# A change to a kernel

A Trainium2 kernel in raw Bass. Each change is traced through the code before it is run; then its result is given, and at the end why.

## The inputs

From the reference program:

~~~python
kernel_name = 'mk_flamingo_gated_d1_seqx_r2_5c27f4'
~~~

The reference program's inputs, by name, type and shape:

~~~text
x: float32 [32, 512, 512]
ctx_1024: float32 [32, 512, 512]
g_xattn: float32 [1]
g_ffn: float32 [1]
L0_xattn_igate_w: float32 [8, 1536]
L0_xattn_igate_b: float32 [8]
L0_xattn_fgate_w: float32 [8, 1536]
L0_xattn_fgate_b: float32 [8]
L0_xattn_out_w: float32 [512]
L0_ffn_Wr: float32 [512, 8]
L0_ffn_br: float32 [8]
L0_ffn_W_up: float32 [4, 512, 1365]
L0_ffn_b_up: float32 [4, 1365]
L0_ffn_W_down: float32 [8, 1365, 512]
L0_ffn_b_down: float32 [8, 512]
~~~

## The kernel

This version passes the check below. Parts that the changes do not touch are left out, as marked.

~~~python
import numpy as np
import concourse.bass as bass
from concourse import mybir
from concourse.alu_op_type import AluOpType as ALU
from contextlib import ExitStack
# ... lines 6 to 11 stand in the diff
AX = mybir.AxisListType
P = 128
E_DIM = 512
TILES = 4
SEQ = TILES * P
HEADS = 8
DH = E_DIM // HEADS
PAIRS = HEADS // 2
CH = E_DIM // P
VW = DH + 1
NEXP = 8
FDIM = int(E_DIM * 4 * (2.0 / 3.0))
FCH = -(-FDIM // P)
FLAST = FDIM - (FCH - 1) * P
# ... lines 26 to 28 left out
QD = 32
# ... lines 30 to 32 left out
XBUF = 5
VBUF = 2
CRING = 3
class Line:
    def __init__(self, sem):
        self.sem, self.n = sem, 0
    def inc(self, instruction, by=1):
        instruction.then_inc(self.sem, by)
        self.n += by
        return self.n
class Chain:
    def __init__(self, eng, sem):
        self.eng, self.line = eng, Line(sem)
    def __call__(self, instruction):
        self.eng.wait_ge(self.line.sem, self.line.inc(instruction))
def spread(ap, axis, n):
    ap = ap.unsqueeze(axis)
    return ap.to_broadcast([n if i == axis else s for i, s in enumerate(ap.shape)])
def newton_rsqrt(step, eng, y, v, t):
    step(eng.scalar_tensor_tensor(out=t, in0=v, scalar=-0.5, in1=y, op0=ALU.mult, op1=ALU.mult))
    step(eng.tensor_tensor(t, t, y, ALU.mult))
    step(eng.scalar_tensor_tensor(out=y, in0=t, scalar=1.5, in1=y, op0=ALU.add, op1=ALU.mult))
def attention(nc, io, NB, dram, sm_all, tg, consts):
# ... lines 56 to 59 left out
    ident, identb, ones = consts["ident"], consts["identb"], consts["ones"]
    with ExitStack() as ctx:
        def sb(name, shape, dt=FP32):
            return ctx.enter_context(nc.sbuf_tensor(name, shape, dt))
        def pb(name, shape, dt=FP32):
            return ctx.enter_context(nc.psum_tensor(name, shape, dt))
        def sem(name):
            return ctx.enter_context(nc.semaphore(name))
# ... lines 68 to 75 left out
        C = sb("C", [P, CRING * 2, SEQ])
        qw = sb("qw", [P, 2, SEQ - P])
        uv = sb("uv", [P, TILES - 1, HEADS, VW])
        S = sb("S", [P, TILES - 1, PAIRS, VW])
# ... lines 80 to 83 left out
        low = sb("low", [P, P]); cs = sb("cs", [P, P]); rise = sb("rise", [P, P]); fall = sb("fall", [P, P])
        wt = sb("wt", [P, P]); nr = sb("nr", [P, P])
        ends = sb("ends", [P, 2, TILES]); prior = sb("prior", [P, 2, TILES]); steps = sb("steps", [P, 2, HEADS])
# ... lines 87 to 101 left out
        EX = pb("EX", [P, 2, SEQ])
        QK = pb("QK", [P, 2, SEQ])
        A = pb("A", [P, 2, TILES, P])
# ... lines 105 to 107 left out
        s = {n: sem("a_" + n) for n in names}
        s_xl = [sem(f"a_xl{i}") for i in range(XBUF)]
        s_xst = [sem(f"a_xst{i}") for i in range(XBUF)]
        s_cd = [sem(f"a_cd{i}") for i in range(VBUF)]
        s_rows, s_probs = sem("a_rows"), sem("a_probs")
# ... lines 113 to 124 left out
        number, bank, freed, ahead, counts, latest = {}, {}, {}, {}, {"act": 0, "dve": 0}, {}
# ... lines 126 to 163 left out
        with nc.Block() as block:
# ... lines 165 to 253 left out
                    pool.wait_ge(tg["sem"], tg["ready"])
# ... lines 255 to 449 left out
                pe.wait_ge(consts["sem"], consts["ready"])
# ... lines 451 to 542 left out
                def product(b, p):
                    g = PAIRS * b + p
                    pe.wait_ge(s["cc"], 2 * g + 2)
                    if p == 0:
                        wait_taken(pe, "st", b, TILES - 2)
                    wait_taken(pe, "qw", b, p)
                    if g:
                        pe.wait_ge(s["an"], g)
                    for j in range(TILES):
                        for par in range(2):
                            for a in range(2):
                                r = slice(DH * a, DH * a + DH)
                                mm = pe.matmul(A[r, par, j, 0:VW], C[:, 2 * (g % CRING) + par, j * P + DH * a:j * P + DH * a + DH],
                                               vc[:, b % 2, j, 2 * p + par, :], start=(j == 0), stop=(j == 0), skip_group_check=True)
                    for j in range(1, TILES):
                        for par in range(2):
                            r = slice(DH * par, DH * par + DH)
                            mm = pe.matmul(A[:, par, j, 0:VW], qw[r, g % 2, (j - 1) * P:j * P], S[r, j - 1, p, :],
                                           start=False, stop=True, skip_group_check=True)
                    mm.then_inc(s["af"], 1)
# ... lines 563 to 633 left out
            def _(dve):
# ... lines 635 to 751 left out
                def gate_peaks(b):
# ... lines 753 to 762 left out
                    for j in range(TILES):
                        rows = slice(QD * j, QD * j + QD)
                        ins = dve.scalar_tensor_tensor(out=peaks[rows, b % 2, j * P:(j + 1) * P], in0=run[rows, :], scalar=incoming[rows, :],
                                                       in1=held[rows, 0, :].bitcast(FP32), op0=ALU.max, op1=ALU.subtract)
                    ins.then_inc(s["xm"], 1)
                def inner_factors(b):
# ... lines 769 to 771 left out
                    for j in range(1, TILES):
                        rows = slice(QD * j, QD * j + QD)
                        dve.tensor_tensor(inner[rows, b % 2, (j - 1) * P:j * P], t[rows, 0:P], held[rows, 1, :].bitcast(FP32), ALU.subtract)
                    dve.tensor_tensor(steps[:, :, :].rearrange("p j h -> p (j h)"), spot[:, :, :].rearrange("p j h -> p (j h)"),
                                      t[:, P - 1:P].to_broadcast([P, 2 * HEADS]), ALU.mult).then_inc(s["td"], 1)
                for i in range(NB + 5):
                    b1, b2, b3, b4, b5 = i - 1, i - 2, i - 3, i - 4, i - 5
# ... lines 779 to 834 left out
class Weights:
    def __init__(self, nc, io, ctx):
        def sb(name, shape, dt):
            return ctx.enter_context(nc.sbuf_tensor(name, shape, dt))
        self.io = io
        self.up = [sb("up_hi", [P, CH, FDIM], FP32R), sb("up_lo", [P, CH, FDIM], FP32R)]
        self.down = [sb("down_hi", [P, FCH, E_DIM], FP32R), sb("down_lo", [P, FCH, E_DIM], FP32R)]
        self.second = sb("down_2nd", [P, E_DIM], FP32R)
        self.raw = sb("w_raw", [P, 2, FDIM + 1], FP32)
        self.loaded = [ctx.enter_context(nc.semaphore(f"w_loaded{n}")) for n in range(2)]
        self.hi_done = ctx.enter_context(nc.semaphore("w_hi_done"))
        self.lo_done = ctx.enter_context(nc.semaphore("w_lo_done"))
        self.laid = ctx.enter_context(nc.semaphore("w_laid"))
        self.pieces = weight_pieces()
    def parts(self, m):
        kind, e, a, b = self.pieces[m]
# ... lines 851 to 859 left out
        for c in range(a, b):
            rows = P if c < FCH - 1 else FLAST
# ... lines 862 to 866 left out
    def load(self, eng, m):
        if m >= 2:
            eng.wait_ge(self.lo_done, m - 1)
        for src, raw, _, _ in self.parts(m):
            eng.dma_start(raw, src).then_inc(self.loaded[m % 2], 16)
    def hi(self, act, m):
        act.wait_ge(*self.due(m))
        for _, raw, hi, _ in self.parts(m):
            ins = act.activation(hi, raw, ACT.Copy)
        ins.then_inc(self.hi_done, 1)
    def lo(self, eng, m):
        eng.wait_ge(self.hi_done, m + 1)
        for _, raw, hi, lo in self.parts(m):
            ins = eng.tensor_tensor(lo, raw, hi.bitcast(FP32), ALU.subtract)
        ins.then_inc(self.lo_done, 1)
    def lay(self, eng, e):
        eng.wait_ge(self.lo_done, self.upto("down", e))
        hi, lo, second = (w.bitcast(FP32) for w in (self.down[0][:, FCH - 1, :], self.down[1][:, FCH - 1, :], self.second[:, :]))
        eng.dma_start(hi[FLAST:P, :], lo[0:SPARE, :]).then_inc(self.laid, 16)
        eng.dma_start(second[0:FLAST, :], hi[0:FLAST, :]).then_inc(self.laid, 16)
# ... lines 887 to 1070 stand in the diff
            return ctx.enter_context(nc.sbuf_tensor(name, shape, dt))
        def sem(name):
            return ctx.enter_context(nc.semaphore("e_" + name))
        xg = sb("xg", [P, 4, XW])
        xT = [sb("xT_hi", [P, CH, BLK], FP32R), sb("xT_lo", [P, CH, BLK], FP32R)]
        mid = [sb("mid_hi", [P, FCH, BLK], FP32R), sb("mid_lo", [P, FCH, BLK], FP32R)]
        z = sb("z", [P, 2, BLK])
        y = sb("y", [P, 4, E_DIM])
# ... lines 1079 to 1092 stand in the diff
            return P if f < FCH - 1 else FLAST
        first_down = weights.upto("down", 0)
        def down_pieces(n):
            e = n // BPE
            return [] if n % BPE or e == 0 else list(range(weights.upto("down", e) - (FCH + 1) // 2, weights.upto("down", e)))
# ... lines 1098 to 1111 stand in the diff
                        sp.wait_ge(s["y"], 4 * BPE * (e - 1))
                    sp.dma_start(bdn[:, e % 2, :], io["bdown"][e].partition_broadcast(P)).then_inc(s_bd[e % 2], 16)
                    while e + 1 < NEXP and m < weights.upto("down", e + 1):
                        weights.load(sp, m)
# ... lines 1116 to 1140 stand in the diff
                    for t in range(4):
                        m = 4 * n + t
                        pool.wait_ge(s["y"], m + 1)
# ... lines 1144 to 1153 stand in the diff
            def _(act):
# ... lines 1155 to 1163 stand in the diff
                    for at, f in enumerate(order):
                        k, r = FCH * n + at, rows_of(f)
                        act.wait_ge(s["up"], k + 1)
                        if k >= 2:
                            act.wait_ge(s["mid"], k - 1)
                        act.activation(z[0:r, k % 2, :], UP[k % 3][0:r, :], ACT.Silu, bias=bup[0:r, e // 2, f:f + 1]).then_inc(s["z"], 1)
                        if more:
                            weights.hi(act, more.pop(0))
                        if at == 1:
                            act.wait_ge(s["hi"], FCH * n + 1)
                            last = [m_[:, FCH - 1, :].bitcast(FP32) for m_ in mid]
                            act.dma_start(last[0][FLAST:P, :], last[0][0:SPARE, :]).then_inc(s["laid"], 16)
                            act.dma_start(last[1][FLAST:LAID, :], last[0][SPARE:FLAST, :]).then_inc(s["laid"], 16)
                        if at == FCH - 3 and n and n % BPE == 0:
                            weights.lay(act, e)
                    more = up_pieces(n)
                    for t in range(4):
                        if n + 1 < NBLK:
                            turn_hi(n + 1, t)
                        if more:
                            weights.hi(act, more.pop(0))
            @block.tensor
            def _(pe):
                def turn(n, c):
                    k = CH * n + c
                    if c == 0:
                        pe.wait_ge(s["rows"], 64 * (n + 1))
                    if k >= 2:
                        pe.wait_ge(s["tlo"], k - 1)
# ... lines 1193 to 1198 stand in the diff
                    e = n // BPE
                    if n % BPE == 0:
                        pe.wait_ge(weights.lo_done, weights.upto("up", e))
                    pe.wait_ge(s["tlo"], CH * (n + 1))
                    for at, f in enumerate(order):
                        k, r = FCH * n + at, rows_of(f)
                        if k >= 3:
                            pe.wait_ge(s["z"], k - 2)
                        first = True
                        for c in range(CH):
                            for wa, xa in ((0, 0), (0, 1), (1, 0)):
                                mm = pe.matmul(UP[k % 3][0:r, :], weights.up[wa][:, c, f * P:f * P + r], xT[xa][:, c, :],
                                               start=first, stop=(c == CH - 1 and wa == 1))
                                first = False
                        mm.then_inc(s["up"], 1)
                    if n % BPE == 0:
                        pe.wait_ge(weights.lo_done, weights.upto("down", e))
                    for t in range(4):
# ... lines 1217 to 1221 left out
                        first = True
                        for f in range(FCH):
# ... lines 1224 to 1226 left out
                            if f < FCH - 1:
                                parts = [(mid[ma][:, f, tt], weights.down[wa][:, f, :]) for ma, wa in ((0, 0), (0, 1), (1, 0))]
                            else:
                                parts = [(mid[0][:, f, tt], weights.down[0][:, f, :]),
                                         (mid[1][0:LAID, f, tt], weights.second[0:LAID, :])]
                                if t == 0:
                                    pe.wait_ge(s["laid"], 32 * (n + 1))
                                    pe.wait_ge(weights.laid, 48 * (e + 1))
# ... lines 1235 to 1240 stand in the diff
                def turn_lo(n, c):
                    k = CH * n + c
                    dve.wait_ge(s["thi"], k + 1)
                    dve.tensor_tensor(xT[1][:, c, :], T[c % 2][:, :], xT[0][:, c, :].bitcast(FP32), ALU.subtract).then_inc(s["tlo"], 1)
                def gate(n):
# ... lines 1246 to 1251 stand in the diff
                for n in range(NBLK):
                    e = n // BPE
                    more = down_pieces(n)
                    for at, f in enumerate(order):
                        k, r = FCH * n + at, rows_of(f)
                        dve.wait_ge(s["z"], k + 1)
                        dve.tensor_copy(mid[0][0:r, f, :], z[0:r, k % 2, :]).then_inc(s["hi"], 1)
                        dve.wait_ge(s["hi"], k + 1)
                        dve.tensor_tensor(mid[1][0:r, f, :], z[0:r, k % 2, :], mid[0][0:r, f, :].bitcast(FP32), ALU.subtract)\
                            .then_inc(s["mid"], 1)
                        if more:
                            weights.lo(dve, more.pop(0))
                    more = up_pieces(n)
                    if n % BPE == 0:
                        dve.wait_ge(s_bd[e % 2], 16 * (e // 2 + 1))
                    for t in range(4):
                        if n + 1 < NBLK:
                            if t == 0:
                                gate(n + 1)
# ... lines 1271 to 1276 stand in the diff
                            dve.wait_ge(s_sc[t], 16 * n)
                        dve.tensor_tensor(y[:, t, :], DN[m % 2][:, :], bdn[:, e % 2, :], ALU.add).then_inc(s["yp"], 1)
                        dve.wait_ge(s["yp"], m + 1)
                        dve.tensor_scalar(y[:, t, :], y[:, t, :], gs[:, n % 2, t:t + 1], None, ALU.mult).then_inc(s["y"], 1)
def program(nc, x, ctx_, g_x, g_f, igw, igb, fgw, fgb, outw, Wr, br, Wup, bup, Wdown, bdown, out):
    NB = x.shape[0]
    NTOK = NB * SEQ
    K = NTOK // NEXP
    io = dict(x=x, ctx=ctx_, igw=igw, igb=igb, fgw=fgw, fgb=fgb, outw=outw, Wr=Wr, br=br,
# ... lines 1286 to 1304 stand in the diff
                step = Chain(pool, s_con)
                step(pool.memset(ident[:, :], 0.0))
                step(pool.memset(ones[:, :], 1.0))
# ... lines 1308 to 1333 stand in the diff
    import concourse.bacc as bacc
    from concourse.bass_utils import run_bass_kernel_spmd
    nc = bacc.Bacc("TRN2", target_bir_lowering=False, num_devices=1)
    arrays, args = {}, []
    for name in _INS:
        a = np.ascontiguousarray(inputs[name])
        arrays[f"in_{name}"] = a
        args.append(nc.dram_tensor(f"in_{name}", a.shape, mybir.dt.from_np(a.dtype), kind="ExternalInput").ap())
    shape = inputs["x"].shape
# ... lines 1343 to 1346 left out
~~~

## The check

Each version is built for the chip and then run in the instruction-level simulator with its race detector on. The run must end, and the outputs must be finite and agree with the reference within bounds. A version can fail by a data race, a semaphore race, a deadlock, NaN or inf, wrong values, a read of memory that it has not written, or a refusal by the build. The simulator fills memory that was never written with NaN and refuses most reads of bytes that still belong to an earlier tile.

## Change 1, to the kernel above

~~~diff
--- before.py
+++ after.py
@@ -6,6 +6,8 @@
 FP32 = mybir.dt.float32
 FP32R = mybir.dt.float32r
 BF16 = mybir.dt.bfloat16
+FP16 = mybir.dt.float16
+U16 = mybir.dt.uint16
 I32 = mybir.dt.int32
 U32 = mybir.dt.uint32
 ACT = mybir.ActivationFunctionType
@@ -887,184 +889,160 @@
         eng.dma_start(second[FLAST:LAID, :], lo[SPARE:FLAST, :]).then_inc(self.laid, 16)
     def upto(self, kind, e):
         return max(m for m, p in enumerate(self.pieces) if p[0] == kind and p[1] <= e) + 1
-def choose(nc, dram, sm_all, slots, weights, consts, NTOK, K):
-    GROUP = P // NEXP
-    SPAN = NTOK // GROUP
-    NT = NTOK // P
-    STEPS = (SPAN - 1).bit_length()
-    VALID = 1 << STEPS
+class Select:
     TOP_BIT = 29
     LOWER = 16
-    U16 = mybir.dt.uint16
-    I16, FP16 = mybir.dt.int16, mybir.dt.float16
-    KC = K // P
-    ident = consts["ident"]
-    with ExitStack() as ctx:
+    HUGE = float(1 << 40)
+    def __init__(self, nc, ctx, sm_all, slots, ident, K):
         def sb(name, shape, dt=FP32):
-            return ctx.enter_context(nc.sbuf_tensor(name, shape, dt))
-        def sem(name):
-            return ctx.enter_context(nc.semaphore("c_" + name))
-        turned = sb("turned", [NT, NEXP, P])
-        V = sb("V", [P, SPAN])
-        hit = sb("hit", [P, SPAN], FP16)
-        over = sb("over", [P, SPAN]); same = sb("same", [P, SPAN]); rank = sb("rank", [P, SPAN])
-        place = sb("place", [P, SPAN])
-        ent = [sb("ent0", [P, SPAN], I16), sb("ent1", [P, SPAN], I16)]
-        moving = sb("moving", [P, SPAN], I16); moved = sb("moved", [P, SPAN], I16)
-        ids = sb("ids", [P, SPAN], I32)
-        count = sb("count", [P, 1], FP16); low = [sb("low0", [P, 1]), sb("low1", [P, 1])]
-        cand = sb("cand", [P, 1]); bit = sb("bit", [P, 1]); low32 = sb("low32", [P, 2], I32)
-        upper = sb("upper", [P, SPAN], I16)
-        lower = sb("lower", [P, SPAN], U16); beyond = sb("beyond", [P, SPAN], U16); key = sb("key", [P, SPAN], U16)
-        same_groups = sb("same_groups", [P, P], FP16)
-        groups32 = sb("groups32", [P, P]); before = sb("before", [P, P])
-        tot = sb("tot", [P, 1]); need = sb("need", [P, 1]); offs = sb("offs", [P, 1]); nq = sb("nq", [P, 1]); wide = sb("wide", [P, P])
-        base = sb("base", [P, P]); jump = sb("jump", [P, P])
-        slot = sb("slot", [P, KC]); home = sb("home", [P, NEXP, KC])
-        begun = sb("begun", [P, NEXP, KC, GROUP]); skip = sb("skip", [P, NEXP, KC, GROUP])
-        pst = ctx.enter_context(nc.psum_tensor("c_pst", [NT, NEXP, P], FP32))
-        pc = ctx.enter_context(nc.psum_tensor("c_pc", [P, 512], FP32))
-        s = {n: sem(n) for n in "turn out saved V pool cnt sum dve tie mm wide bases jump lower list done".split()}
-        halves = V[:, :].bitcast(U16)
-        with nc.Block() as block:
-            @block.sync
-            def _(sp):
-                for m in range(2):
-                    weights.load(sp, m)
-                sp.wait_ge(s["out"], 1)
-                sp.dma_start(dram["gates"].rearrange("e (t p) -> t e p", p=P), turned[:, :, :]).then_inc(s["saved"], 16)
-                sp.wait_ge(s["saved"], 16)
-                sp.dma_start(V[:, :], dram["gates"].rearrange("e (q n) -> (e q) n", q=GROUP)).then_inc(s["V"], 16)
-                for m in range(2, weights.upto("down", 0)):
-                    weights.load(sp, m)
-                sp.wait_ge(s["done"], 1)
-                sp.dma_start(dram["list"].rearrange("(g n) o -> g (n o)", g=P), ids[:, :]).then_inc(s["list"], 16)
-                sp.wait_ge(s["list"], 16)
-            @block.scalar
-            def _(act):
-                first = weights.upto("down", 0)
-                weights.hi(act, 0)
-                weights.hi(act, 1)
-                act.wait_ge(s["V"], 16)
-                act.activation(lower[:, :], halves[:, 0:2 * SPAN:2], ACT.Copy).then_inc(s["lower"], 1)
-                for m in range(2, first):
-                    weights.hi(act, m)
-                weights.lay(act, 0)
-                act.preload_act_table_set("silu_and_others")
-            @block.gpsimd
-            def _(pool):
-                step = Chain(pool, s["pool"])
-                g3 = groups32[:, :].rearrange("k (a b) -> k a b", b=GROUP)
-                step(pool.memset(groups32[:, :], 1.0))
-                step(pool.affine_select(out=g3, in_=g3, compare_op=ALU.is_ge, fill=0.0, base=0,
-                                        pattern=[[-GROUP, NEXP], [0, GROUP]], channel_multiplier=1))
-                step(pool.affine_select(out=g3, in_=g3, compare_op=ALU.is_ge, fill=0.0, base=GROUP - 1,
-                                        pattern=[[GROUP, NEXP], [0, GROUP]], channel_multiplier=-1))
-                step(pool.affine_select(out=before[:, :], in_=groups32[:, :], compare_op=ALU.is_gt, fill=0.0, base=0,
-                                        pattern=[[1, P]], channel_multiplier=-1))
-                step(pool.tensor_copy(same_groups[:, :], groups32[:, :]))
-                step(pool.iota(place[:, :], pattern=[[1, SPAN]], base=0, channel_multiplier=0, allow_small_or_imprecise_dtypes=True))
-                step(pool.iota(slot[:, :], pattern=[[P, KC]], base=0, channel_multiplier=1, allow_small_or_imprecise_dtypes=True))
-                step(pool.iota(home[:, :, :], pattern=[[NTOK, NEXP], [P, KC]], base=0, channel_multiplier=1, allow_small_or_imprecise_dtypes=True))
-                for m in range(weights.upto("down", 0)):
-                    weights.lo(pool, m)
-                pool.wait_ge(s["jump"], 1)
-                b3 = base[:, :].rearrange("p (e q) -> p e q", e=NEXP)
-                j3 = jump[:, :].rearrange("p (e q) -> p e q", e=NEXP)
-                for e in range(NEXP):
-                    ins = pool.tensor_tensor(begun[:, e, :, :], spread(b3[:, e, :], 1, KC), spread(slot[:, :], 2, GROUP), ALU.subtract)
-                step(ins)
-                step(pool.tensor_scalar(begun[:, :, :, :], begun[:, :, :, :], 0.0, None, ALU.is_le))
-                for e in range(NEXP):
-                    ins = pool.tensor_tensor(skip[:, e, :, 0:GROUP - 1], begun[:, e, :, 1:GROUP], spread(j3[:, e, 0:GROUP - 1], 1, KC), ALU.mult)
-                step(ins)
-                step(pool.memset(skip[:, :, :, GROUP - 1:GROUP], 0.0))
-                w = GROUP
-                while w > 1:
-                    w //= 2
-                    step(pool.tensor_tensor(skip[:, :, :, 0:w], skip[:, :, :, 0:w], skip[:, :, :, w:2 * w], ALU.add))
-                step(pool.tensor_tensor(home[:, :, :], skip[:, :, :, 0], home[:, :, :], ALU.add))
-                step(pool.tensor_copy(slots[:, :].rearrange("p (e t) -> p e t", e=NEXP), home[:, :, :]))
-            @block.tensor
-            def _(pe):
-                for e in range(NEXP):
-                    mm = pe.transpose(pst[:, e, :], sm_all[:, :, e], ident[:, :])
-                mm.then_inc(s["turn"], 1)
-                pe.wait_ge(s["pool"], 5)
-                for n in range(TOP_BIT + 1):
-                    pe.wait_ge(s["cnt"], n + 1)
-                    pe.matmul(pc[:, 0:1], same_groups[:, :], count[:, :], start=True, stop=True).then_inc(s["sum"], 1)
-                pe.wait_ge(s["tie"], 1)
-                pe.matmul(pc[:, 0:1], groups32[:, :], tot[:, :], start=True, stop=True).then_inc(s["mm"], 1)
-                pe.wait_ge(s["tie"], 2)
-                pe.matmul(pc[:, 0:1], before[:, :], offs[:, :], start=True, stop=True).then_inc(s["mm"], 1)
-                pe.wait_ge(s["wide"], 1)
-                pe.matmul(pc[:, 0:P], wide[:, :], before[:, :], start=True, stop=True)
-                pe.matmul(pc[:, P:2 * P], wide[:, :], ident[:, :], start=True, stop=True).then_inc(s["bases"], 1)
-            @block.vector
-            def _(dve):
-                step = Chain(dve, s["dve"])
-                dve.wait_ge(s["turn"], 1)
-                dve.tensor_copy(turned[:, :, :], pst[:, :, :]).then_inc(s["out"], 1)
-                dve.wait_ge(s["V"], 16)
-                step(dve.tensor_copy(upper[:, :], halves[:, 1:2 * SPAN:2].bitcast(I16)))
-                rounds = 0
-                for part, bits in enumerate((TOP_BIT - LOWER + 1, LOWER)):
-                    if part:
-                        dve.wait_ge(s["lower"], 1)
-                        step(dve.scalar_tensor_tensor(out=key[:, :], in0=upper[:, :], scalar=low[0][:, :], in1=lower[:, :], op0=ALU.is_equal, op1=ALU.mult))
-                        step(dve.tensor_scalar(beyond[:, :], upper[:, :], low[0][:, :], float((1 << LOWER) - 1), ALU.is_gt, ALU.mult))
-                        step(dve.tensor_tensor(key[:, :], key[:, :], beyond[:, :], ALU.add))
-                    value = low[part]
-                    step(dve.memset(value[:, :], 0.0))
-                    step(dve.memset(cand[:, :], float(1 << (bits - 1))))
-                    for k in range(bits - 1, -1, -1):
-                        dve.tensor_scalar(hit[:, :], (key if part else upper)[:, :], cand[:, :], 0.0, ALU.is_ge, ALU.add, accum_out=count[:, :])\
-                            .then_inc(s["cnt"], 1)
-                        rounds += 1
-                        dve.wait_ge(s["sum"], rounds)
-                        step(dve.tensor_scalar(bit[:, :], pc[:, 0:1], float(K), float(1 << k), ALU.is_ge, ALU.mult))
-                        if k:
-                            step(dve.scalar_tensor_tensor(out=cand[:, :], in0=bit[:, :], scalar=float(1 << (k - 1)), in1=value[:, :], op0=ALU.add, op1=ALU.add))
-                        step(dve.tensor_tensor(value[:, :], value[:, :], bit[:, :], ALU.add))
-                step(dve.tensor_scalar(low32[:, 0:1], low[0][:, :], float(1 << LOWER), None, ALU.mult))
-                step(dve.tensor_copy(low32[:, 1:2], low[1][:, :]))
-                step(dve.tensor_tensor(low32[:, 0:1], low32[:, 0:1], low32[:, 1:2], ALU.bitwise_or))
-                least = low32[:, 0:1].bitcast(FP32)
-                dve.wait_ge(s["pool"], 8)
-                dve.tensor_scalar(over[:, :], V[:, :], least, 0.0, ALU.is_gt, ALU.add, accum_out=tot[:, :]).then_inc(s["tie"], 1)
-                dve.tensor_scalar(same[:, :], V[:, :], least, 0.0, ALU.is_equal, ALU.add, accum_out=offs[:, :])
-                dve.wait_ge(s["mm"], 1)
-                step(dve.tensor_scalar(need[:, :], pc[:, 0:1], -1.0, float(K), ALU.mult, ALU.add))
-                dve.tensor_tensor_scan(rank[:, :], same[:, :], same[:, :], 0.0, ALU.add, ALU.bypass).then_inc(s["tie"], 1)
-                dve.wait_ge(s["mm"], 2)
-                step(dve.tensor_tensor(need[:, :], need[:, :], pc[:, 0:1], ALU.subtract))
-                step(dve.scalar_tensor_tensor(out=same[:, :], in0=rank[:, :], scalar=need[:, :], in1=same[:, :], op0=ALU.is_le, op1=ALU.mult))
-                step(dve.tensor_tensor(over[:, :], over[:, :], same[:, :], ALU.add))
-                step(dve.tensor_tensor_scan(rank[:, :], over[:, :], over[:, :], 0.0, ALU.add, ALU.bypass))
-                step(dve.tensor_copy(nq[:, :], rank[:, SPAN - 1:SPAN]))
-                dve.tensor_scalar(wide[:, :], groups32[:, :], 0.0, nq[:, :], ALU.mult, ALU.add).then_inc(s["wide"], 1)
-                step(dve.tensor_tensor(rank[:, :], place[:, :], rank[:, :], ALU.subtract))
-                step(dve.scalar_tensor_tensor(out=ent[0][:, :], in0=rank[:, :], scalar=float(VALID + 1), in1=over[:, :], op0=ALU.add, op1=ALU.mult))
-                dve.wait_ge(s["bases"], 1)
-                dve.tensor_copy(base[:, :], pc[:, 0:P])
-                dve.tensor_scalar(jump[:, :], pc[:, P:2 * P], -1.0, float(SPAN), ALU.mult, ALU.add).then_inc(s["jump"], 1)
-                for k in range(STEPS):
-                    old, new = ent[k % 2], ent[1 - k % 2]
-                    d = 1 << k
-                    step(dve.tensor_scalar(moving[:, :], old[:, :], d, None, ALU.bitwise_and))
-                    step(dve.scalar_tensor_tensor(out=new[:, :], in0=moving[:, :], scalar=0.0, in1=old[:, :], op0=ALU.is_equal, op1=ALU.mult))
-                    step(dve.tensor_tensor(moved[:, :], old[:, :], new[:, :], ALU.subtract))
-                    step(dve.tensor_tensor(new[:, 0:SPAN - d], new[:, 0:SPAN - d], moved[:, d:SPAN], ALU.add))
-                step(dve.tensor_scalar(moving[:, :], ent[STEPS % 2][:, :], VALID - 1, None, ALU.bitwise_and))
-                step(dve.tensor_tensor(rank[:, :], place[:, :], moving[:, :], ALU.add))
-                dve.tensor_scalar(ids[:, :], rank[:, :], consts["span0"][:, 0:1], None, ALU.add).then_inc(s["done"], 1)
-def experts(nc, io, dram, slots, weights, tg, consts, NTOK, K):
+            return ctx.enter_context(nc.sbuf_tensor("c_" + name, shape, dt))
+        self.sm_all, self.slots, self.ident, self.K = sm_all, slots, ident, K
+        self.KC = K // P
+        self.groups = [list(range(a, min(a + 3, self.KC))) for a in range(0, self.KC, 3)]
+        self.steps = [("turn", 0)] + [("upper", k) for k in range(self.TOP_BIT - self.LOWER, -1, -1)] \
+            + [("lower", k) for k in range(self.LOWER - 1, -1, -1)] + [("ties", 0), ("base", 0)] \
+            + [("rows", g) for g in range(len(self.groups))]
+        self.V = sb("V", [P, P]); self.key = sb("key", [P, P]); self.beyond = sb("beyond", [P, P])
+        self.hit = sb("hit", [P, P], FP16)
+        self.over = sb("over", [P, P]); self.same = sb("same", [P, P]); self.rank = sb("rank", [P, P])
+        self.cand = [sb("cand0", [P, 1]), sb("cand1", [P, 1])]
+        self.ends = sb("ends", [P, 2])
+        self.low = sb("low", [P, 1]); self.low32 = sb("low32", [P, 2], I32)
+        self.count = sb("count", [P, 1], BF16); self.tot = sb("tot", [P, 1], BF16); self.ties = sb("ties", [P, 1], BF16)
+        self.taken = sb("taken", [P, 1], BF16)
+        self.need = sb("need", [P, 1]); self.base = sb("base", [P, 1]); self.past = sb("past", [P, 1])
+        self.begun = sb("begun", [P, 3 * P], FP16)
+        self.within = [sb("within0", [P, 3 * P], FP16), sb("within1", [P, 3 * P], FP16)]
+        self.places = sb("places", [P, P + 1], FP16)
+        self.token = sb("token", [P, self.KC])
+        self.huge = sb("huge", [P, P], BF16); self.onesb = sb("onesb", [P, P], BF16)
+        self.ahead32 = sb("ahead32", [P, P]); self.ahead = sb("ahead", [P, P], BF16)
+        self.less = sb("less", [P, 1])
+        self.slot_row = sb("slot_row", [P, K], FP16)
+        self.slot_end = sb("slot_end", [P, self.KC])
+        self.bank = ctx.enter_context(nc.psum_tensor("c_bank", [P, 512], FP32))
+        self.made, self.asked, self.answered, self.own, self.ids = (ctx.enter_context(nc.semaphore("c_" + n)) for n in
+                                                                    ("made", "asked", "answered", "own", "ids"))
+        self.MADE = 9
+        self.step = None
+    def constants(self, pool):
+        step = Chain(pool, self.made)
+        step(pool.memset(self.huge[:, :], self.HUGE))
+        step(pool.memset(self.less[:, :], -float(self.K) / P))
+        step(pool.memset(self.less[0:1, :], 0.5 - float(self.K) / P))
+        step(pool.memset(self.ahead32[:, :], 1.0))
+        step(pool.tensor_copy(self.onesb[:, :], self.ahead32[:, :]))
+        step(pool.affine_select(out=self.ahead32[:, :], in_=self.ahead32[:, :], compare_op=ALU.is_gt, fill=0.0, base=0,
+                                pattern=[[1, P]], channel_multiplier=-1))
+        pool.tensor_copy(self.ahead[:, :], self.ahead32[:, :]).then_inc(self.made, 1)
+        pool.iota(self.places[:, P:P + 1], pattern=[[0, 1]], base=0, channel_multiplier=P, allow_small_or_imprecise_dtypes=True)
+        pool.iota(self.slot_end[:, :], pattern=[[P, self.KC]], base=1, channel_multiplier=1, allow_small_or_imprecise_dtypes=True)\
+            .then_inc(self.made, 1)
+        pool.iota(self.slot_row[:, :], pattern=[[1, self.K]], base=0, channel_multiplier=0, allow_small_or_imprecise_dtypes=True)\
+            .then_inc(self.made, 1)
+    def product(self, pe, e, i):
+        kind, g = self.steps[i]
+        bank, pc = self.bank, self.bank[:, 511:512]
+        if e or i:
+            pe.wait_ge(self.asked, len(self.steps) * e + i)
+        if kind == "turn":
+            mm = pe.transpose(bank[:, 0:P], self.sm_all[:, :, e], self.ident[:, :])
+        elif kind in ("upper", "lower"):
+            mm = pe.matmul(pc, self.huge[:, :], self.count[:, :], start=True, stop=True)
+        elif kind == "ties":
+            pe.matmul(pc, self.onesb[:, :], self.tot[:, :], start=True, stop=False)
+            mm = pe.matmul(pc, self.ahead[:, :], self.ties[:, :], start=False, stop=True)
+        elif kind == "base":
+            mm = pe.matmul(pc, self.ahead[:, :], self.taken[:, :], start=True, stop=True)
+        else:
+            for j in range(len(self.groups[g])):
+                mm = pe.matmul(bank[:, j * (P + 1):(j + 1) * (P + 1)], self.within[g % 2][:, j * P:(j + 1) * P], self.places[:, :],
+                               start=True, stop=True)
+        mm.then_inc(self.answered, 1)
+    def reach(self, dve, values, cand, bit):
+        dve.tensor_scalar(self.hit[:, :], values, cand[:, :], self.less[:, :], ALU.is_ge, ALU.add, accum_out=self.count[:, :])\
+            .then_inc(self.asked, 1)
+        half = float(1 << (bit - 1)) if bit else 0.0
+        dve.tensor_scalar(self.ends[:, 0:1], cand[:, :], -half if bit else -1.0, None, ALU.add)
+        self.step(dve.tensor_scalar(self.ends[:, 1:2], cand[:, :], half, None, ALU.add))
+    def lie_within(self, dve, g):
+        first, n = self.groups[g][0] * P, len(self.groups[g]) * P
+        row = self.slot_row[:, first:first + n]
+        self.step(dve.tensor_scalar(self.begun[:, 0:n], row, self.base[:, :], None, ALU.is_ge))
+        return dve.scalar_tensor_tensor(out=self.within[g % 2][:, 0:n], in0=row, scalar=self.past[:, :], in1=self.begun[:, 0:n],
+                                        op0=ALU.is_lt, op1=ALU.mult)
+    def decide(self, dve, e, i):
+        kind, g = self.steps[i]
+        bank, pc = self.bank, self.bank[:, 511:512]
+        if self.step is None:
+            self.step = Chain(dve, self.own)
+        step = self.step
+        halves = self.V[:, :].bitcast(U16)
+        upper, lower = halves[:, 1:2 * P:2], halves[:, 0:2 * P:2]
+        dve.wait_ge(self.answered, len(self.steps) * e + i + 1)
+        if kind == "turn":
+            step(dve.memset(self.cand[0][:, :], float(1 << (self.TOP_BIT - self.LOWER))))
+            step(dve.tensor_copy(self.V[:, :], bank[:, 0:P]))
+            if e == 0:
+                dve.wait_ge(self.made, 3)
+            self.reach(dve, upper, self.cand[0], self.TOP_BIT - self.LOWER)
+        elif kind in ("upper", "lower"):
+            old, new = self.cand[(i - 1) % 2], self.cand[i % 2]
+            step(dve.tensor_scalar(new[:, :], pc, self.ends[:, 0:1], self.ends[:, 1:2], ALU.max, ALU.min))
+            if g:
+                self.reach(dve, upper if kind == "upper" else self.key[:, :], new, g - 1)
+            elif kind == "upper":
+                dve.tensor_copy(self.low[:, :], new[:, :])
+                step(dve.scalar_tensor_tensor(out=self.key[:, :], in0=upper, scalar=new[:, :], in1=lower, op0=ALU.is_equal, op1=ALU.mult))
+                step(dve.tensor_scalar(self.beyond[:, :], upper, new[:, :], float((1 << self.LOWER) - 1), ALU.is_gt, ALU.mult))
+                step(dve.memset(new[:, :], float(1 << (self.LOWER - 1))))
+                step(dve.tensor_tensor(self.key[:, :], self.key[:, :], self.beyond[:, :], ALU.add))
+                self.reach(dve, self.key[:, :], new, self.LOWER - 1)
+            else:
+                step(dve.tensor_scalar(self.low32[:, 0:1], self.low[:, :], float(1 << self.LOWER), None, ALU.mult))
+                step(dve.tensor_copy(self.low32[:, 1:2], new[:, :]))
+                step(dve.tensor_tensor(self.low32[:, 0:1], self.low32[:, 0:1], self.low32[:, 1:2], ALU.bitwise_or))
+                least = self.low32[:, 0:1].bitcast(FP32)
+                step(dve.tensor_scalar(self.over[:, :], self.V[:, :], least, 0.0, ALU.is_gt, ALU.add, accum_out=self.tot[:, :]))
+                dve.tensor_scalar(self.same[:, :], self.V[:, :], least, 0.0, ALU.is_equal, ALU.add, accum_out=self.ties[:, :])\
+                    .then_inc(self.asked, 1)
+                dve.wait_ge(self.asked, len(self.steps) * e + i + 1)
+                step(dve.tensor_tensor_scan(self.rank[:, :], self.same[:, :], self.same[:, :], 0.0, ALU.add, ALU.bypass))
+        elif kind == "ties":
+            step(dve.tensor_scalar(self.need[:, :], pc, -1.0, float(self.K), ALU.mult, ALU.add))
+            step(dve.scalar_tensor_tensor(out=self.same[:, :], in0=self.rank[:, :], scalar=self.need[:, :], in1=self.same[:, :], op0=ALU.is_le, op1=ALU.mult))
+            step(dve.tensor_tensor(self.over[:, :], self.over[:, :], self.same[:, :], ALU.add))
+            step(dve.tensor_tensor_scan(self.rank[:, :], self.over[:, :], self.over[:, :], 0.0, ALU.add, ALU.bypass))
+            dve.tensor_copy(self.taken[:, :], self.rank[:, P - 1:P]).then_inc(self.asked, 1)
+        elif kind == "base":
+            step(dve.tensor_copy(self.base[:, :], pc))
+            if e == 0:
+                dve.wait_ge(self.made, self.MADE)
+            step(dve.tensor_tensor(self.past[:, :], self.base[:, :], self.rank[:, P - 1:P], ALU.add))
+            step(dve.tensor_scalar(self.places[:, 0:P], self.rank[:, :], self.base[:, :], None, ALU.add))
+            self.lie_within(dve, 0).then_inc(self.asked, 1)
+            dve.wait_ge(self.asked, len(self.steps) * e + i + 1)
+            step(self.lie_within(dve, 1))
+        else:
+            for j, b in enumerate(self.groups[g]):
+                at = j * (P + 1)
+                ins = dve.tensor_scalar(self.hit[:, :], bank[:, at:at + P], self.slot_end[:, b:b + 1], bank[:, at + P:at + P + 1],
+                                        ALU.is_lt, ALU.add, accum_out=self.token[:, b:b + 1])
+            ins.then_inc(self.asked, 1)
+            dve.wait_ge(self.asked, len(self.steps) * e + i + 1)
+            a, b = self.groups[g][0], self.groups[g][-1] + 1
+            dve.tensor_copy(self.slots[:, e * self.KC + a:e * self.KC + b], self.token[:, a:b]).then_inc(self.ids, 1)
+            if g + 2 < len(self.groups):
+                step(self.lie_within(dve, g + 2))
+    def listed(self, n):
+        e, last = n * TILES // self.KC, (n * TILES + TILES - 1) % self.KC
+        return len(self.groups) * e + last // 3 + 1
+def experts(nc, io, dram, sm_all, slots, weights, tg, consts, NTOK, K):
     BLK = 4 * P
     BPE = K // BLK
     NBLK = NEXP * BPE
     ident = consts["ident"]
-    rows_v, list_v = dram["xf"], dram["list"]
+    rows_v = dram["xf"]
     out_rows = io["out"].rearrange("b s e -> (b s) e")
     with ExitStack() as ctx:
         def sb(name, shape, dt=FP32):
@@ -1079,14 +1057,13 @@
         gs = sb("gs", [P, 2, 4])
         bup = sb("bup", [P, NEXP // 2, FCH])
         bdn = sb("bdn", [P, 2, E_DIM])
-        idx = sb("idx", [P, 2, 4], I32)
         UP = [ctx.enter_context(nc.psum_tensor(f"UP{n}", [P, BLK], FP32)) for n in range(3)]
         DN = [ctx.enter_context(nc.psum_tensor(f"DN{n}", [P, E_DIM], FP32)) for n in range(2)]
         T = [ctx.enter_context(nc.psum_tensor(f"TT{n}", [P, BLK], FP32)) for n in range(2)]
         s = {n: sem(n) for n in "bup rows up z hi mid dn yp y tfull thi tlo gs dve laid".split()}
-        s_ix = [sem(f"ix{n}") for n in range(2)]
         s_sc = [sem(f"sc{n}") for n in range(4)]
         s_bd = [sem(f"bd{n}") for n in range(2)]
+        select = Select(nc, ctx, sm_all, slots, ident, K)
         order = [FCH - 1] + list(range(FCH - 1))
         turn_of = {f: at for at, f in enumerate(order)}
         def rows_of(f):
@@ -1098,14 +1075,22 @@
         def up_pieces(n):
             e = (n + 1) // BPE
             return list(range(weights.upto("up", e) - CH, weights.upto("up", e))) if (n + 1) % BPE == 0 and e % 2 == 0 and e < NEXP else []
+        SELECT_AT = (2, 4, 6, 8)
+        def next_steps(n, t):
+            e, first = n // BPE + 1, ((n % BPE) * 4 + t) * len(SELECT_AT)
+            return {f: first + j for j, f in enumerate(SELECT_AT) if e < NEXP and first + j < len(select.steps)}
         with nc.Block() as block:
             @block.sync
             def _(sp):
                 full = (FCH - 1) * P
+                for m in range(2):
+                    weights.load(sp, m)
                 with nc.allow_non_contiguous_dma(reason="biases by partition, once"):
                     for g in range(NEXP // 2):
                         sp.dma_start(bup[:, g, 0:FCH - 1], io["bup"][g, 0:full].rearrange("(c p) -> p c", p=P)).then_inc(s["bup"], 16)
                         sp.dma_start(bup[0:FLAST, g, FCH - 1:FCH], io["bup"][g, full:FDIM].unsqueeze(1)).then_inc(s["bup"], 16)
+                for m in range(2, first_down):
+                    weights.load(sp, m)
                 m = first_down
                 for e in range(NEXP):
                     if e >= 2:
@@ -1116,25 +1101,18 @@
                         m += 1
             @block.gpsimd
             def _(pool):
-                def list_rows(n):
-                    if n >= 2:
-                        for t in range(4):
-                            pool.wait_ge(s_sc[t], 16 * (n - 1))
-                    for t in range(4):
-                        pool.indirect_dma_start(idx[:, n % 2, t:t + 1], None, list_v, bass.IndirectOffsetOnAxis(
-                            ap=slots[:, 4 * n + t:4 * n + t + 1], axis=0)).then_inc(s_ix[n % 2], 16)
                 def gather(n):
-                    pool.wait_ge(s_ix[n % 2], 64 * (n // 2 + 1))
+                    pool.wait_ge(select.ids, select.listed(n))
                     if n >= 1:
                         pool.wait_ge(s["tfull"], CH * n)
                         pool.wait_ge(s["gs"], n)
                     for t in range(4):
                         pool.indirect_dma_start(xg[:, t, :], None, rows_v, bass.IndirectOffsetOnAxis(
-                            ap=idx[:, n % 2, t:t + 1].bitcast(U32), axis=0)).then_inc(s["rows"], 16)
-                list_rows(0)
+                            ap=slots[:, 4 * n + t:4 * n + t + 1], axis=0)).then_inc(s["rows"], 16)
+                select.constants(pool)
+                for m in range(first_down):
+                    weights.lo(pool, m)
                 gather(0)
-                if NBLK > 1:
-                    list_rows(1)
                 for n in range(NBLK):
                     if n + 1 < NBLK:
                         gather(n + 1)
@@ -1144,10 +1122,8 @@
                         if n % BPE == 0 and n and t == 0:
                             for u in range(4):
                                 pool.wait_ge(s_sc[u], 16 * n)
-                        pool.indirect_dma_start(out_rows, bass.IndirectOffsetOnAxis(ap=idx[:, n % 2, t:t + 1].bitcast(U32), axis=0),
+                        pool.indirect_dma_start(out_rows, bass.IndirectOffsetOnAxis(ap=slots[:, m:m + 1], axis=0),
                                                 y[:, t, :], None, compute_op=ALU.add).then_inc(s_sc[t], 16)
-                    if n + 2 < NBLK:
-                        list_rows(n + 2)
                 for t in range(4):
                     pool.wait_ge(s_sc[t], 16 * NBLK)
             @block.scalar
@@ -1155,9 +1131,13 @@
                 def turn_hi(n, c):
                     act.wait_ge(s["tfull"], CH * n + c + 1)
                     act.activation(xT[0][:, c, :], T[c % 2][:, :], ACT.Copy).then_inc(s["thi"], 1)
+                for m in range(first_down):
+                    weights.hi(act, m)
+                act.preload_act_table_set("silu_and_others")
                 act.wait_ge(s["bup"], 16 * NEXP)
                 for c in range(CH):
                     turn_hi(0, c)
+                weights.lay(act, 0)
                 for n in range(NBLK):
                     e = n // BPE
                     more = down_pieces(n)
@@ -1193,6 +1173,10 @@
                     for t in range(4):
                         mm = pe.transpose(T[c % 2][:, t * P:(t + 1) * P], xg[:, t, c * P:(c + 1) * P], ident[:, :])
                     mm.then_inc(s["tfull"], 1)
+                for i in range(len(select.steps)):
+                    if i == 1:
+                        pe.wait_ge(select.made, 7)
+                    select.product(pe, 0, i)
                 for c in range(CH):
                     turn(0, c)
                 for n in range(NBLK):
@@ -1235,6 +1219,8 @@
                             for lhs, rhs in parts:
                                 mm = pe.matmul(DN[m % 2][:, :], lhs, rhs, start=first, stop=(f == FCH - 1 and lhs is parts[-1][0]))
                                 first = False
+                            if f in next_steps(n, t):
+                                select.product(pe, e + 1, next_steps(n, t)[f])
                         mm.then_inc(s["dn"], 1)
             @block.vector
             def _(dve):
@@ -1246,6 +1232,8 @@
                     e = n // BPE
                     dve.wait_ge(s["rows"], 64 * (n + 1))
                     dve.tensor_scalar(gs[:, n % 2, :], xg[:, :, E_DIM + e], tg["ap"][:, 1:2], None, ALU.mult).then_inc(s["gs"], 1)
+                for i in range(len(select.steps)):
+                    select.decide(dve, 0, i)
                 gate(0)
                 for c in range(CH):
                     turn_lo(0, c)
@@ -1271,6 +1259,8 @@
                             turn_lo(n + 1, t)
                         if more:
                             weights.lo(dve, more.pop(0))
+                        for i in next_steps(n, t).values():
+                            select.decide(dve, e + 1, i)
                         m = 4 * n + t
                         dve.wait_ge(s["dn"], m + 1)
                         if n:
@@ -1286,19 +1276,15 @@
               Wup=Wup, bup=bup, Wdown=Wdown, bdown=bdown, out=out)
     dram = {
         "xf": nc.dram_tensor("rows_scratch", (NTOK, XW), FP32).ap(),
-        "gates": nc.dram_tensor("gates_scratch", (NEXP, NTOK), FP32).ap(),
-        "list": nc.dram_tensor("list_scratch", (NEXP * NTOK, 1), I32).ap(),
     }
     with ExitStack() as c:
         def sb(name, shape, dt=FP32):
             return c.enter_context(nc.sbuf_tensor(name, shape, dt))
         ident = sb("ident", [P, P]); ones = sb("ones", [P, P]); identb = sb("identb", [P, P], BF16)
         tgt = sb("tanh_g", [P, 2])
-        span0 = sb("span0", [P, 1]); part = sb("part", [P, 1], I32)
         sm_all = sb("sm_all", [P, NB * TILES, NEXP])
         slots = sb("slots", [P, NEXP * K // P], U32)
-        s_con, s_g, s_tg, s_sp = (c.enter_context(nc.semaphore(n)) for n in ("s_con", "s_g", "s_tg", "s_sp"))
-        SPAN = NTOK // (P // NEXP)
+        s_con, s_g, s_tg = (c.enter_context(nc.semaphore(n)) for n in ("s_con", "s_g", "s_tg"))
         with nc.Block() as block:
             @block.gpsimd
             def _(pool):
@@ -1308,26 +1294,18 @@
                 step(pool.affine_select(out=ident[:, :], in_=ident[:, :], compare_op=ALU.not_equal, fill=1.0,
                                         base=0, pattern=[[-1, P]], channel_multiplier=1))
                 step(pool.tensor_copy(identb[:, :], ident[:, :]))
-                step(pool.iota(part[:, :], pattern=[[0, 1]], base=0, channel_multiplier=SPAN))
             @block.scalar
             def _(act):
                 act.dma_start(tgt[:, 0:1], g_x.partition_broadcast(P)).then_inc(s_g, 16)
                 act.dma_start(tgt[:, 1:2], g_f.partition_broadcast(P)).then_inc(s_g, 16)
                 act.wait_ge(s_g, 32)
                 act.activation(tgt[:, :], tgt[:, :], ACT.Tanh).then_inc(s_tg, 1)
-            @block.vector
-            def _(dve):
-                dve.wait_ge(s_con, 5)
-                dve.tensor_scalar(part[:, :], part[:, :], NTOK - 1, None, ALU.bitwise_and).then_inc(s_sp, 1)
-                dve.wait_ge(s_sp, 1)
-                dve.tensor_copy(span0[:, :], part[:, :]).then_inc(s_sp, 1)
-        consts = dict(ident=ident, identb=identb, ones=ones, span0=span0, sem=s_con, ready=5)
+        consts = dict(ident=ident, identb=identb, ones=ones, sem=s_con, ready=4)
         tg = dict(sem=s_tg, ready=1, ap=tgt)
         attention(nc, io, NB, dram, sm_all, tg, consts)
         with ExitStack() as wctx:
             weights = Weights(nc, io, wctx)
-            choose(nc, dram, sm_all, slots, weights, consts, NTOK, K)
-            experts(nc, io, dram, slots, weights, tg, consts, NTOK, K)
+            experts(nc, io, dram, sm_all, slots, weights, tg, consts, NTOK, K)
 _INS = ["x", "ctx_1024", "g_xattn", "g_ffn", "L0_xattn_igate_w", "L0_xattn_igate_b", "L0_xattn_fgate_w", "L0_xattn_fgate_b",
         "L0_xattn_out_w", "L0_ffn_Wr", "L0_ffn_br", "L0_ffn_W_up", "L0_ffn_b_up", "L0_ffn_W_down", "L0_ffn_b_down"]
 def kernel(**inputs):
~~~

### Trace

1. The hunks, in order.
 - Globals `FP16`, `U16` appear.
 - `choose` (own block, DRAM `gates` and `list`, banks `c_pst`, `c_pc`) goes. Class `Select` comes: about 11 KiB of SBUF, bank `c_bank`, semaphores `made, asked, answered, own, ids`.
 - `experts` takes `sm_all`, drops `idx`, `s_ix` and `list_rows`, and adds `select` and `next_steps`.
 - SP loads first weights, Pool makes constants and runs `lo`, ACT runs `hi` and `lay(0)`.
 - Gather and scatter index by `slots`.
 - PE and DVE run expert 0's steps first, and later ones inside the down phase.
 - `program` drops `span0` and `part`; `ready` becomes 4.

2. Sizes. `bank[:, 0:P]` receives the transpose of `sm_all[:, :, e]`, which has NB*TILES columns, so the code fits NB = 32: NTOK 16384, K 2048, KC 16, BPE 4, NBLK 32. NB itself is `x.shape[0]`, 32 by the input list. Groups are five of 3 and one of 1. Steps: 1+14+16+2+6 = 39. Slots per expert are 4 blocks * 4 t * 4 = 64, so 39 fit; the last three fall at n%4 = 2, t = 1.

3. Space, in bytes per partition, with FDIM 1365, FCH 11.
 - Weights: 43680 + 45056 + 2048 + 10928 = 101712.
 - Experts, with XW at 520 (its value is not printed): xg 8320, xT 16384, mid 45056, z 4096, y 8192, gs 32, bup 176, bdn 4096, together 86352.
 - Select: seven work tiles 3328; narrow ones 48; begun and within 2304; places 258; token and slot_end 128; huge, onesb, ahead32, ahead 1280; less 4; slot_row 4096; together 11446.
 - Globals: ident, ones, identb 1280, tgt 8, sm_all 4096, slots 512, together 5896.
 - The sum is 205406, under the roughly 212992 usable in the Trainium skill's SBUF page, even with some padding of the narrow tiles. PSUM: 3+2+2+1 = 8 banks, exactly full.

4. `made`: huge 1, less 2 and 3, ahead32 4, onesb 5, affine 6, ahead 7, slot_end 8, slot_row 9. `MADE = 9` agrees. DVE waits 3 before reading `less`; PE waits 7 before `huge`. Column P of `places` has no increment of its own, but each Pool core finishes it before `slot_end`, whose increment comes when all cores are done. Closed by `dve.wait_ge(self.made, self.MADE)` before `lie_within(...).then_inc(self.asked, 1)`, which PE waits on.

5. `asked`: does each step add one? turn: `reach`. upper and lower with g>0: `reach`. upper 0: `reach` on key. lower 0: the ties accumulation. ties: `taken`. base: `lie_within(0)`. rows: `ins`. That is 39 per expert. PE step i waits 39e+i, DVE waits `answered` 39e+i+1. For e=1, i=0 PE waits 39, which is rows 5 of expert 0, after its reads of the bank. No collision and no reused count.

6. The search. The first cand is 8192 with half 4096; `max` with ends0 then `min` with ends1 picks cand-half or cand+half by the sign of pc. With K/P = 16, count in partition 0 is hits - 15.5, at most 112.5, which has eight significant bits and is exact in bf16; the others are integers up to 112. The product sum is (total - K + 0.5)*2^40, never zero. At bit 0 a miss gives cand-1, a hit keeps cand. The result is the greatest value reached by at least K. The second part starts at 32768, half 16384, on `key`, exact in FP32.
 This needs `scalar2` to seed the accumulator, not to be added to each element. The former code had 0.0 there, which does not tell the two apart, and the Trainium skill does not say. `token` with `bank[:, at+P]` relies on the same reading. This remains a risk.

7. Ties and base. pc = all `tot` plus earlier `ties`, two matmuls in one group in column 511, start then no start. `need` = K - pc, then `rank <= need`. The scan gives within-row counts; `base` is the sum of earlier rows. tot, ties, taken are at most 128, exact in bf16.

8. Rows. `within[q, slot]` is 1 for the one q holding the slot, so the bank returns base+rank and 128q. Places are at most 2048 and 128q at most 16256: both exact in FP16. Counting values below slot+1 gives the position p, so token = 128q+p, the natural row of `rows_scratch`. Three outputs end at column 387, inside the bank. Each is `start=True`, which clears bits only and not data.

9. Buffers of `within`: rows g reads g%2; `lie_within(g+2)` is written after `answered` for rows g, so PE has finished. Rows 1 reads `within[1]`, written in base after its `asked`; is that early? PE rows 1 waits for rows 0's `asked`, issued after `step(self.lie_within(dve, 1))`. Ordered. Last: g=3 makes group 5, 128 columns.

10. DVE hazards. `ends[:, 0:1]` precedes a stepped write on the same queue. `low` copies `new`, then three ops, two of them stepped before the memset. `token` is read after the wait on `asked`. In rows three ops write `hit` back to back without a wait; nobody reads `hit`. The skill's stale results concern a read after write, and it calls the VectorE queue strict FIFO; how the detector treats such write pairs is not shown.

11. `listed(n)`: n=0 gives 2 (columns 0-5 cover 0-3), n=1 gives 3 (0-8 cover 4-7), n=2 gives 4 (0-11), n=3 gives 6; n=4 gives 6+2 = 8. Every value covers its four columns. Other columns of `slots` written meanwhile are disjoint.

12. Deadlock at start? SP load m waits `lo_done` m-1, Pool `lo` waits `hi_done`, ACT `hi` waits its load: none needs PE. PE and DVE selection needs only `made`, issued first by Pool. Gather(0) waits `ids` 2, from DVE. ACT `turn_hi(0)` follows the gather, then `lay(0)` gives the 48 that PE awaits at t=0.

13. Deadlock inside? PE at (n, t), f=2 waits DVE's previous step, done at t-1 or just before. DVE at (n, t) passes `turn_lo(n+1, t)`, which needs PE's transpose; where `turn(n+1, t)` stands is in left-out lines 1217 to 1221. DVE's old wait on it before `dn` does not prove that it precedes f=2. A usual place before `first = True` fits, and lines 1224 to 1226, inside the f loop, are also hidden. The printed lines show no cycle. The bank of DN stays open, but `product` writes only `c_bank`.

14. `lo_done` now has Pool then DVE as sources in one block. DVE's first `lo` is at n=4; PE at n=0 waited for `upto("down", 0)`, and DVE's dn waits follow it. No mixing.

15. Constants: identb is increment 4, matching `ready=4`. Scatter waits across experts stay, and ids are unique within one expert.

16. No fault is established. The riskiest new access is PE's read of `within` and `places`, closed by the `asked` wait. Remaining doubts are the accumulator seed, the bf16 accumulator outputs (the former code used FP16 for `count`), and the triple write of `hit`. The forecast is a pass.

Verdict before the run: it passes the check (chance of passing: 77 in 100).

### Result

The version failed with a data race.

~~~text
RaceCondition: Single-core race (core 0)
WRITE(c_hit) without proper synchronization with prior op WRITE(c_hit) which is DVE instruction #2717, but this WRITE is only synchronized with DVE instructions through #2716.
Prior Instruction I-34788 : DVE TensorScalarPtr wait:S[c_answered]>=34 out=[dt.float16@c_hit_set:[[128, 128], [1, 128]], dt.float32@c_token_set:[[16, 128], [1, 1]]] in=[dt.float32@c_bank_set:[[512, 128], [1, 128]], dt.float32@c_slot_end_set:[[16, 128], [1, 1]], dt.float32@c_bank_set+128:[[512, 128], [1, 1]]] op0=AluOpType.is_lt reverse0=False op1=AluOpType.add reverse1=False apply_transpose=False is_tensor_scalar_addr=False is_scalar_tensor_tensor=False is_tensor_tensor_scan=False negate_second_output=False 
Current Instruction I-34789 : DVE TensorScalarPtr out=[dt.float16@c_hit_set:[[128, 128], [1, 128]], dt.float32@c_token_set+1:[[16, 128], [1, 1]]] in=[dt.float32@c_bank_set+129:[[512, 128], [1, 128]], dt.float32@c_slot_end_set+1:[[16, 128], [1, 1]], dt.float32@c_bank_set+257:[[512, 128], [1, 1]]] op0=AluOpType.is_lt reverse0=False op1=AluOpType.add reverse1=False apply_transpose=False is_tensor_scalar_addr=False is_scalar_tensor_tensor=False is_tensor_tensor_scan=False negate_second_output=False 
~~~

## Why change 1 failed

Another version passed the same check. Against the failing version:

~~~diff
--- before.py
+++ after.py
@@ -903,7 +903,7 @@
             + [("lower", k) for k in range(self.LOWER - 1, -1, -1)] + [("ties", 0), ("base", 0)] \
             + [("rows", g) for g in range(len(self.groups))]
         self.V = sb("V", [P, P]); self.key = sb("key", [P, P]); self.beyond = sb("beyond", [P, P])
-        self.hit = sb("hit", [P, P], FP16)
+        self.hit = sb("hit", [P, P], FP16); self.early = sb("early", [P, 3, P], FP16)
         self.over = sb("over", [P, P]); self.same = sb("same", [P, P]); self.rank = sb("rank", [P, P])
         self.cand = [sb("cand0", [P, 1]), sb("cand1", [P, 1])]
         self.ends = sb("ends", [P, 2])
@@ -1026,7 +1026,7 @@
         else:
             for j, b in enumerate(self.groups[g]):
                 at = j * (P + 1)
-                ins = dve.tensor_scalar(self.hit[:, :], bank[:, at:at + P], self.slot_end[:, b:b + 1], bank[:, at + P:at + P + 1],
+                ins = dve.tensor_scalar(self.early[:, j, :], bank[:, at:at + P], self.slot_end[:, b:b + 1], bank[:, at + P:at + P + 1],
                                         ALU.is_lt, ALU.add, accum_out=self.token[:, b:b + 1])
             ins.then_inc(self.asked, 1)
             dve.wait_ge(self.asked, len(self.steps) * e + i + 1)
~~~

The fault is in the `rows` branch of `decide`. Its loop `for j, b in enumerate(self.groups[g])` issues up to three `dve.tensor_scalar` instructions, and all of them take `self.hit[:, :]` as output. Only the last gets `ins.then_inc(self.asked, 1)`.

The message names the first pair. I-34788 waits on `c_answered` >= 34, which is step index 33 of expert 0 (1 + 14 + 16 + 2), so `("rows", 0)` with j = 0. I-34789 reads `c_bank` from offset 129, so j = 1. It writes `c_hit` while ordered only after DVE instructions through #2716, and the earlier write is #2717. The deciding rule comes from the message: a second Vector write to the same bytes needs a wait covering the first or an explicit drain between them, even though both run on the Vector engine.

Both repair hunks are needed: `self.early` has three slices and each instruction writes `self.early[:, j, :]`. The next group reuses them only after `dve.wait_ge(self.asked, ...)`. This removes the overlap itself, so it is more than silencing.

A chip would not be harmed. No instruction reads `hit`, and the accumulators go to separate `token` columns, so the order of the scratch writes cannot change a result. The code settles that; only the checker objects.

The trace in hindsight. Step 10 went wrong, and step 16 listed the same write pair only as a doubt and forecast a pass. Step 10 noted "In rows three ops write `hit` back to back without a wait; nobody reads `hit`", then left the matter with "how the detector treats such write pairs is not shown". It weighed the harm to the result, while the check fails on such an unordered pair of Vector writes to the same bytes, whether or not they are read. The Trainium skill's strict FIFO statement for the VectorE queue gives issue order, and its page on VectorE warns that the drain does not make dependent accesses safe; neither frees a write pair from the race detector.

The printed code hinted at the rule: `choose` let each round's `hit` write be followed by `dve.wait_ge(s["sum"], rounds)`, and `reach` follows its `hit` write with a stepped instruction. The `rows` loop alone rewrites the tile with nothing between.

The counts of 39 steps and 205406 bytes recount correctly under the trace's stated assumptions, and the 16 columns of `c_token` in the message confirm KC = 16. The accumulator-seed and bf16 doubts of step 16 raise no failure in the passing version.

To carry over. When a new loop of Vector instructions uses one scratch tile as the unused main output beside `accum_out`, check that a wait or an explicit drain separates successive writes or that each has its own slice, since the race detector flags the pair even if nobody reads the tile.
